# A change to a kernel

A Trainium2 kernel in Tile for eight cores. Each change is traced through the code before it is run; then its result is given, and at the end why.

## The inputs

From the reference program:

~~~python
kernel_name = 'mk_prb_d1_jaxref_r8_c9dc63'
_drawn_inputs = setup_float32
def setup_float32(seed: int=0):
    np.random.seed(seed)
    _w = jnp.asarray
    def _L0_attn_setup():
        import jax, jax.numpy as jnp
        import numpy as np
        HEADS = 16
        SCALE = 8.0
        EPS = 1e-12
        def _l2norm(t):
            n = jnp.sqrt(jnp.sum(t * t, axis=-1, keepdims=True))
            return t / jnp.maximum(n, EPS)
        key = jax.random.key(0)
        k0, k1, k2, k3, k4 = jax.random.split(key, 5)
        b, n, d = (1, 512, 128)
        w_scale = 1.0 / np.sqrt(d)
        return {'x': jax.random.normal(k0, (b, n, d), dtype=jnp.float32), 'Wq': jax.random.normal(k1, (d, d), dtype=jnp.float32) * w_scale, 'Wk': jax.random.normal(k2, (d, d), dtype=jnp.float32) * w_scale, 'Wv': jax.random.normal(k3, (d, d), dtype=jnp.float32) * w_scale, 'Wo': jax.random.normal(k4, (d, d), dtype=jnp.float32) * w_scale}
    _L0_attn_in = _L0_attn_setup()
    def _L0_ffn_setup():
        import jax, jax.numpy as jnp
        import numpy as np
        B, S, H, M, E, K = (4, 256, 128, 512, 8, 2)
        key = jax.random.key(0)
        ks = jax.random.split(key, 6)
        x = jax.random.normal(ks[0], (B, S, H), dtype=jnp.float32)
        Wr = jax.random.normal(ks[1], (E, H), dtype=jnp.float32) * (1.0 / np.sqrt(H))
        W1 = jax.random.normal(ks[2], (E, M, H), dtype=jnp.float32) * np.sqrt(2.0 / (H + M))
        b1 = jax.random.normal(ks[3], (E, M), dtype=jnp.float32) * 1e-06
        W2 = jax.random.normal(ks[4], (E, H, M), dtype=jnp.float32) * np.sqrt(2.0 / (H + M))
        b2 = jax.random.normal(ks[5], (E, H), dtype=jnp.float32) * 1e-06
        return {'x': x, 'Wr': Wr, 'W1': W1, 'b1': b1, 'W2': W2, 'b2': b2}
    _L0_ffn_in = _L0_ffn_setup()
    _d = {'L0_attn_x': _L0_attn_in['x'], 'L0_attn_Wq': _L0_attn_in['Wq'], 'L0_attn_Wk': _L0_attn_in['Wk'], 'L0_attn_Wv': _L0_attn_in['Wv'], 'L0_attn_Wo': _L0_attn_in['Wo'], 'L0_ffn_Wr': _L0_ffn_in['Wr'], 'L0_ffn_W1': _L0_ffn_in['W1'], 'L0_ffn_b1': _L0_ffn_in['b1'], 'L0_ffn_W2': _L0_ffn_in['W2'], 'L0_ffn_b2': _L0_ffn_in['b2']}
    _x0 = _d['L0_attn_x']
    _d['L0_attn_x'] = jax.random.normal(jax.random.fold_in(jax.random.key(0), 1), (16, 512, 128), dtype=_x0.dtype)
    del _x0
    return _d
def setup_float32(seed=0):
    import zlib
    import numpy as np
    out = dict(_drawn_inputs(seed))
    spreads = {}
    factors = {}
    for name, (base, spread) in spreads.items():
        noise = np.random.default_rng([zlib.crc32(name.encode()), seed]).standard_normal(out[name].shape)
        drawn = base * np.exp(spread * noise) if base else spread * noise
        out[name] = jnp.asarray(drawn.astype(out[name].dtype))
    for name, factor in factors.items():
        out[name] = (out[name] * factor).astype(out[name].dtype)
    return out
def setup_inputs():
    return {k: jnp.asarray(v).astype(jnp.bfloat16) for k, v in setup_float32(0).items()}
~~~

## The kernel

This version passes the check below. Lines that stand in the diff are not repeated here, as marked.

~~~python
# ... lines 1 to 13 stand in the diff
    return {"L0_attn_x": (("core_a", "core_b", "hbm"), None, None)}
def kernel(tc, ins, outs):
    nc = tc.nc
    x = ins["L0_attn_x"]
    W1, b1, W2, b2 = (ins["L0_ffn_" + n] for n in ("W1", "b1", "W2", "b2"))
    out = outs[0][:, :, :]
    with (
        tc.sbuf_pool(name="const", bufs=1) as cp,
        tc.sbuf_pool(name="work", bufs=2) as wp,
        tc.sbuf_pool(name="epool", bufs=5) as ep,
# ... lines 24 to 49 stand in the diff
        for i in range(2):
            nc.sync.dma_start_transpose(w1f[:, :, i * 2048:(i + 1) * 2048], W1r[i * 2048:(i + 1) * 2048])
            nc.sync.dma_start_transpose(w2f[:, :, i * 512:(i + 1) * 512], W2r[i * 512:(i + 1) * 512])
# ... lines 53 to 119 stand in the diff
        nc.scalar.copy(wall[:, 0:384], pw[:])
        stats(0)
        prs = []
        for i in range(2):
            pr = pu.tile([128, 2, 512], F32, name="pr", tag="u")
            for j in range(2):
                nc.tensor.matmul(pr[:, j, 0:384], lhsT=xT[:, i * 2 + j], rhs=wall[:, 0:384], start=True, stop=True)
            sq = wp.tile([128, 2, 256], F32, name="sq")
            nc.scalar.activation(sq[:], pr[:, :, 0:256], AF.Square)
            prs.append((pr, sq))
        def proj1(i):
            for j in range(2):
                t = 4 + i * 2 + j
# ... lines 133 to 250 stand in the diff
            for t in range(4):
                nc.tensor.transpose(pk[:, t], qk1[:, t, 128:256], ident[:])
# ... lines 253 to 296 stand in the diff
            nc.vector.reciprocal(gw[:, 0], gw[:, 0])
            nc.vector.tensor_tensor(gw[:, 1], gw[:, 1], gw[:, 0], op=ALU.mult)
            for k in range(2):
# ... lines 300 to 323 stand in the diff
                nc.tensor.transpose(pb[:, c], b1s[:, c * 128:(c + 1) * 128], ident[0:8, 0:8])
            nc.vector.tensor_copy(b1T[:], pb[:])
        def gate_T():
# ... lines 327 to 471 stand in the diff
~~~

## The check

Each version is built for the chip and then run in the instruction-level simulator with its race detector on. The run must end, and the outputs must be finite and agree with the reference within bounds. A version can fail by a data race, a semaphore race, a deadlock, NaN or inf, wrong values, a read of memory that it has not written, or a refusal by the build. The simulator fills memory that was never written with NaN and refuses most reads of bytes that still belong to an earlier tile. Tile gives a tile its slot at its first write; tiles of one tag take their slots in the order in which the code first writes them, while other ready work may be reordered; a deadlock over slots is found when the kernel is built.

## Change 1, to the kernel above

~~~diff
--- before.py
+++ after.py
@@ -1,13 +1,13 @@
 from concourse import mybir
 import concourse.bass as bass
 from concourse.masks import make_identity
-from concourse.kernels.custom_comms.mesh import tile_mesh_allgather_device
 BF = mybir.dt.bfloat16
 F32 = mybir.dt.float32
 U32 = mybir.dt.uint32
 AF = mybir.ActivationFunctionType
 ALU = mybir.AluOpType
 AX = mybir.AxisListType
+ET = mybir.EngineType
 CORES = [list(range(8))]
 CAP = 64
 def input_shard_spec():
@@ -24,26 +24,30 @@
         tc.psum_pool(name="pu", bufs=2) as pu,
         tc.psum_pool(name="pav", bufs=1) as pav,
         tc.psum_pool(name="pm", bufs=2) as pm,
-        tc.manual_schedule(engines={mybir.EngineType.PE, mybir.EngineType.Activation, mybir.EngineType.DVE}),
+        tc.manual_schedule(engines={ET.PE, ET.Activation, ET.DVE}),
     ):
-        x_sb = cp.tile([128, 8, 128], BF, name="x_sb")
-        xT = cp.tile([128, 8, 128], BF, name="xT")
-        w1T = cp.tile([128, 8, 4, 128], BF, name="w1T")
-        w2T = cp.tile([128, 4, 8, 128], BF, name="w2T")
-        wqkv = cp.tile([128, 3, 128], BF, name="wqkv")
-        wr = cp.tile([8, 128], BF, name="wr")
-        wo = cp.tile([128, 128], BF, name="wo")
-        b1s = cp.tile([8, 512], BF, name="b1s")
-        b2s = cp.tile([8, 128], BF, name="b2s")
+        def T(shape, dt, name):
+            return cp.tile(shape, dt, name=name)
+        x_sb = T([128, 8, 128], BF, "x_sb")
+        x2 = T([128, 4, 256], BF, "x2")
+        xT = T([128, 8, 128], BF, "xT")
+        w1T = T([128, 8, 4, 128], BF, "w1T")
+        w2T = T([128, 4, 8, 128], BF, "w2T")
+        wqkv = T([128, 3, 128], BF, "wqkv")
+        wr = T([8, 128], BF, "wr")
+        wo = T([128, 128], BF, "wo")
+        b1s = T([8, 512], BF, "b1s")
+        b2s = T([8, 128], BF, "b2s")
         xr = x.rearrange("b (t p) d -> p (b t) d", p=128)
         xTf = xT[:].rearrange("p t i -> p (t i)").unsqueeze(1)
-        for i, n in enumerate(("Wq", "Wk", "Wv")):
-            nc.scalar.dma_start(out=wqkv[:, i], in_=ins["L0_attn_" + n][:, :])
-        for b in range(2):
-            nc.sync.dma_start_transpose(xTf[:, :, b * 512:(b + 1) * 512], x[b])
-            nc.sync.dma_start(out=x_sb[:, b * 4:b * 4 + 4], in_=xr[:, b * 4:b * 4 + 4])
-            if b == 0:
-                nc.sync.dma_start(out=wr[:], in_=ins["L0_ffn_Wr"][:, :])
+        nc.scalar.dma_start(out=wqkv[:, 0], in_=ins["L0_attn_Wq"][:, :])
+        nc.scalar.dma_start(out=wqkv[:, 1], in_=ins["L0_attn_Wk"][:, :])
+        nc.sync.dma_start_transpose(xTf[:, :, 0:512], x[0])
+        nc.sync.dma_start(out=wqkv[:, 2], in_=ins["L0_attn_Wv"][:, :])
+        nc.sync.dma_start(out=x_sb[:, 0:4], in_=xr[:, 0:4])
+        nc.sync.dma_start_transpose(xTf[:, :, 512:1024], x[1])
+        nc.sync.dma_start(out=x_sb[:, 4:8], in_=xr[:, 4:8])
+        nc.sync.dma_start(out=wr[:], in_=ins["L0_ffn_Wr"][:, :])
         w1f = w1T[:].rearrange("p e c m -> p (e c m)").unsqueeze(1)
         w2f = w2T[:].rearrange("p c e h -> p c (e h)")
         W1r, W2r = W1.rearrange("e m h -> (e m) h"), W2.rearrange("e h m -> (e h) m")
@@ -53,67 +57,68 @@
         nc.sync.dma_start(out=b1s[:], in_=b1[:, :])
         nc.sync.dma_start(out=wo[:], in_=ins["L0_attn_Wo"][:, :])
         nc.sync.dma_start(out=b2s[:], in_=b2[:, :])
-        eps = cp.tile([128, 1], F32, name="eps")
+        nc.sync.dma_start(out=x2[:], in_=x.rearrange("b (t p k) d -> p (b t) (k d)", p=128, k=2))
+        eps = T([128, 1], F32, "eps")
         nc.gpsimd.memset(eps[:], 1e-5)
-        ident = cp.tile([128, 128], BF, name="ident")
+        ident = T([128, 128], BF, "ident")
         make_identity(nc, ident[:])
-        msk = cp.tile([128, 16], F32, name="msk")
+        msk = T([128, 16], F32, "msk")
         nc.gpsimd.memset(msk[:], 1.0)
         nc.gpsimd.affine_select(msk[:], msk[:], pattern=[[-8, 16]], compare_op=ALU.is_ge, fill=0.0, base=0, channel_multiplier=1)
         nc.gpsimd.affine_select(msk[:], msk[:], pattern=[[8, 16]], compare_op=ALU.is_ge, fill=0.0, base=7, channel_multiplier=-1)
-        va = cp.tile([128, 8, 16, 9], BF, name="va")
+        va = T([128, 8, 16, 9], BF, "va")
         for b in range(2):
             nc.gpsimd.memset(va[:, b * 4:b * 4 + 4, :, 8:9], 1.0)
-        tri = cp.tile([128, 128], BF, name="tri")
+        tri = T([128, 128], BF, "tri")
         nc.gpsimd.memset(tri[:], 1.0)
         nc.gpsimd.affine_select(tri[:], tri[:], pattern=[[1, 128]], compare_op=ALU.is_gt, fill=0.0, base=0, channel_multiplier=-1)
-        iota8 = cp.tile([128, 8], F32, name="iota8")
+        iota8 = T([128, 8], F32, "iota8")
         nc.gpsimd.iota(iota8[:], pattern=[[1, 8]], base=0, channel_multiplier=0, allow_small_or_imprecise_dtypes=True)
-        iotac = cp.tile([128, CAP, 8], BF, name="iotac")
-        nc.gpsimd.iota(iotac[:], pattern=[[1, CAP], [0, 8]], base=1, channel_multiplier=0, allow_small_or_imprecise_dtypes=True)
-        iota256 = cp.tile([128, 256], BF, name="iota256")
-        nc.gpsimd.iota(iota256[:], pattern=[[1, 256]], base=0, channel_multiplier=0, allow_small_or_imprecise_dtypes=True)
-        inf = cp.tile([128, 8, 8, 2], BF, name="inf")
+        iotac = T([128, CAP], BF, "iotac")
+        nc.gpsimd.iota(iotac[:], pattern=[[1, CAP]], base=1, channel_multiplier=0, allow_small_or_imprecise_dtypes=True)
+        iota256 = T([128, 256], BF, "iota256")
+        nc.gpsimd.iota(iota256[:], pattern=[[1, 2], [2, 128]], base=0, channel_multiplier=0, allow_small_or_imprecise_dtypes=True)
+        inf = T([128, 8, 8, 2], BF, "inf")
         for par in range(2):
             nc.gpsimd.iota(inf[:, par::2, :, 0], pattern=[[0, 4], [0, 8]], base=128 * par, channel_multiplier=1, allow_small_or_imprecise_dtypes=True)
-        wall = cp.tile([128, 400], BF, name="wall")
-        st = cp.tile([128, 8, 6], F32, name="st")
-        mv = cp.tile([128, 8, 2], F32, name="mv")
-        std = cp.tile([128, 8], F32, name="std")
-        stdx = cp.tile([128, 1], F32, name="stdx")
-        rstd = cp.tile([128, 8], F32, name="rstd")
-        fl = cp.tile([128, 8], F32, name="fl")
-        ss = cp.tile([128, 8, 32], F32, name="ss")
-        rin = cp.tile([128, 8, 32], F32, name="rin")
-        raw = cp.tile([128, 4, 384], F32, name="raw")
-        qx = cp.tile([128, 2, 16, 512], BF, name="qx")
-        qT = cp.tile([128, 2, 512], BF, name="qT")
-        kT = cp.tile([128, 2, 512], BF, name="kT")
-        lg = cp.tile([128, 8, 8], F32, name="lg")
-        b1T = cp.tile([128, 4, 8], F32, name="b1T")
-        cent = cp.tile([128, 128], BF, name="cent")
-        comb = cp.tile([128, 8, 4, 256], BF, name="comb")
-        y = cp.tile([128, 8, 4, 128], BF, name="y")
-        gT = cp.tile([8, 8, 128], BF, name="gT")
-        sinf = cp.tile([128, 8, 4, 2], F32, name="sinf")
-        xn = cp.tile([128, 8, 128], BF, name="xn")
-        disp = cp.tile([128, 8, CAP, 8], BF, name="disp")
-        xs = cp.tile([128, 8, 8, CAP], BF, name="xs")
-        o = cp.tile([128, 8, 16, 8], BF, name="o")
-        gateb = cp.tile([128, 8, 8], BF, name="gateb")
+        wall = T([128, 400], BF, "wall")
+        st = T([128, 8, 6], F32, "st")
+        mv = T([128, 8, 2], F32, "mv")
+        std = T([128, 4], F32, "std")
+        stdx = T([128, 1], F32, "stdx")
+        rstd = T([128, 8], F32, "rstd")
+        fl = T([128, 8], F32, "fl")
+        ss = T([128, 8, 33], F32, "ss")
+        rin = T([128, 8, 33], F32, "rin")
+        raw = T([128, 4, 384], F32, "raw")
+        qx = T([128, 2, 16, 512], BF, "qx")
+        qT = T([128, 2, 512], BF, "qT")
+        kT = T([128, 2, 512], BF, "kT")
+        lg = T([128, 8, 8], F32, "lg")
+        b1T = T([128, 4, 8], F32, "b1T")
+        cent = T([128, 128], BF, "cent")
+        comb = T([128, 8, 4, 256], BF, "comb")
+        y = T([128, 8, 4, 128], BF, "y")
+        gT = T([8, 4, 2, 128], BF, "gT")
+        sinf = T([128, 8, 4, 2], F32, "sinf")
+        xn = T([128, 8, 128], BF, "xn")
+        disp = T([128, 8, 8, CAP], BF, "disp")
+        xs = T([128, 8, 8, CAP], BF, "xs")
+        o = T([128, 8, 16, 8], BF, "o")
+        gateb = T([128, 8, 8], BF, "gateb")
+        own = [T([128, 256], BF, f"own{i}") for i in range(4)]
+        every = [T([128, 8, 256], BF, f"every{i}") for i in range(4)]
         def stats(b):
-            T = slice(b * 4, b * 4 + 4)
+            R = slice(b * 4, b * 4 + 4)
             for t in range(b * 4, b * 4 + 4):
                 nc.vector.bn_stats(st[:, t], x_sb[:, t])
             for t in range(b * 4, b * 4 + 4):
                 nc.vector.bn_aggr(mv[:, t], st[:, t])
-            nc.vector.tensor_scalar(fl[:, T], mv[:, T, 1], 1e-5, 1e-24, op0=ALU.add, op1=ALU.mult)
+            nc.vector.tensor_scalar(fl[:, R], mv[:, R, 1], 1e-5, 1e-24, op0=ALU.add, op1=ALU.mult)
         def floor(b):
-            T = slice(b * 4, b * 4 + 4)
-            nc.vector.tensor_tensor(ss[:, T], ss[:, T], fl[:, T].unsqueeze(2).to_broadcast([128, 4, 32]), op=ALU.max)
-        def v_evac(t, pr):
-            nc.scalar.activation(va[:, t, :, 0:8], pr.rearrange("p (h d) -> p h d", d=8), AF.Copy, scale=rstd[:, t:t + 1])
-        nc.scalar.activation(std[:, 0:1], eps[:], AF.Sqrt)
+            R = slice(b * 4, b * 4 + 4)
+            nc.vector.tensor_tensor(ss[:, R, 0:32], ss[:, R, 0:32], fl[:, R].unsqueeze(2).to_broadcast([128, 4, 32]), op=ALU.max)
+        nc.scalar.activation(stdx[:], eps[:], AF.Sqrt)
         nc.vector.tensor_scalar(cent[:], ident[:], -1.0 / 128.0, None, op0=ALU.add)
         pw = pm.tile([128, 384], F32, name="pw", tag="m")
         nc.tensor.matmul(pw[:], lhsT=cent[:], rhs=wqkv[:].rearrange("p a f -> p (a f)"), start=True, stop=True)
@@ -133,118 +138,114 @@
                 pr = pav.tile([128, 384], F32, name=f"prb{j}", tag=f"av{j}")
                 nc.tensor.matmul(pr[:], lhsT=xT[:, t], rhs=wall[:, 0:384], start=True, stop=True)
                 nc.scalar.copy(raw[:, t - 4], pr[:])
-        wrf = cp.tile([8, 128], F32, name="wrf")
-        wrm = cp.tile([8, 1], F32, name="wrm")
-        wrh = cp.tile([8, 2, 128], BF, name="wrh")
-        nc.vector.tensor_reduce(wrm[:], wr[:], op=ALU.add, axis=AX.X)
-        nc.vector.tensor_scalar(wrm[:], wrm[:], 1.0 / 128.0, None, op0=ALU.mult)
-        nc.vector.tensor_scalar(wrf[:], wr[:], wrm[:], None, op0=ALU.subtract)
-        nc.vector.tensor_copy(wrh[:, 0], wrf[:])
+        nc.scalar.activation(std[:], mv[:, 0:4, 1], AF.Sqrt, bias=eps[:])
         for i in range(2):
-            nc.vector.tensor_reduce(ss[:, 2 * i:2 * i + 2], prs[i][1][:].rearrange("p t (h d) -> p t h d", d=8), op=ALU.add, axis=AX.X)
+            nc.vector.tensor_reduce(ss[:, 2 * i:2 * i + 2, 0:32], prs[i][1][:].rearrange("p t (h d) -> p t h d", d=8), op=ALU.add, axis=AX.X)
         floor(0)
-        proj1(0)
-        nrm = cp.tile([128, 4, 32], F32, name="nrm")
-        nc.scalar.activation(nrm[:], ss[:, 0:4], AF.Sqrt)
-        nc.vector.tensor_tensor(wrh[:, 1], wrf[:], wrh[:, 0], op=ALU.subtract)
-        stats(1)
-        nc.scalar.activation(std[:], mv[:, :, 1], AF.Sqrt, bias=eps[:])
+        nrm = T([128, 4, 32], F32, "nrm")
+        nc.scalar.activation(nrm[:], ss[:, 0:4, 0:32], AF.Sqrt)
+        nc.vector.reciprocal(rstd[:, 0:4], std[:])
         nc.scalar.activation(stdx[:], eps[:], AF.Exp)
-        nc.vector.reciprocal(rin[:, 0:4], nrm[:])
+        nc.vector.reciprocal(rin[:, 0:4, 0:32], nrm[:])
         qk = wp.tile([128, 4, 256], BF, name="qk")
         for t in range(4):
             nc.vector.tensor_tensor(
                 qk[:, t].rearrange("p (h d) -> p h d", d=8),
                 prs[t // 2][0][:, t % 2, 0:256].rearrange("p (h d) -> p h d", d=8),
-                rin[:, t].unsqueeze(2).to_broadcast([128, 32, 8]), op=ALU.mult)
-        nc.vector.reciprocal(rstd[:], std[:])
-        proj1(1)
+                rin[:, t, 0:32].unsqueeze(2).to_broadcast([128, 32, 8]), op=ALU.mult)
+        proj1(0)
         for t in range(4):
-            v_evac(t, prs[t // 2][0][:, t % 2, 256:384])
+            nc.scalar.activation(va[:, t, :, 0:8], prs[t // 2][0][:, t % 2, 256:384].rearrange("p (h d) -> p h d", d=8), AF.Copy, scale=rstd[:, t:t + 1])
         pk = pm.tile([128, 4, 128], BF, name="pk", tag="m")
         pqq = pm.tile([128, 4, 128], BF, name="pqq", tag="m")
         for t in range(4):
             nc.tensor.transpose(pk[:, t], qk[:, t, 128:256], ident[:])
             nc.tensor.transpose(pqq[:, t], qk[:, t, 0:128], ident[:])
         nc.scalar.copy(kT[:, 0], pk[:].rearrange("p t i -> p (t i)"))
-        def q_mask(b, h):
-            nc.vector.tensor_scalar(qx[:, b, h], qT[:, b], msk[:, h:h + 1], None, op0=ALU.mult)
+        def masks(b, *hs):
+            for h in hs:
+                nc.vector.tensor_scalar(qx[:, b, h], qT[:, b], msk[:, h:h + 1], None, op0=ALU.mult)
         nc.vector.tensor_copy(qT[:, 0], pqq[:].rearrange("p t i -> p (t i)"))
-        for h in range(4):
-            q_mask(0, h)
+        masks(0, 0, 1, 2, 3)
+        proj1(1)
         def units():
-            r = []
-            for h in range(0, 16, 2):
-                r.append(([[(h + k, 2, 0), (h + k, 2, 1), (h + k, 2, 2), (h + k, 0, 0)] for k in range(2)],
-                          lambda E: E[:].rearrange("p g (n i) -> p g n i", n=4)[:, :, 2:4]))
-            for h in range(0, 16, 4):
-                r.append(([[(h + 2 * k, 1, 0), (h + 2 * k, 1, 1), (h + 2 * k + 1, 1, 0), (h + 2 * k + 1, 1, 1)] for k in range(2)],
-                          lambda E: E[:].rearrange("p g (n i) -> p g n i", n=4)[:, :, 1::2]))
-            for h in range(0, 16, 2):
-                r.append(([[(h + k, 3, j) for j in range(4)] for k in range(2)], lambda E: E[:, :, 384:512]))
+            dg = lambda h0, a: [(h0 + k, it, it) for k in range(4) for it in (a, a + 1)]
+            f1 = lambda h0: [(h0 + k, 1, 0) for k in range(8)]
+            f2 = [(h, it, jt) for h in range(16) for it, jt in ((2, 0), (2, 1), (3, 0), (3, 1), (3, 2))]
+            r = [dg(0, 0), dg(4, 0), f1(0), dg(8, 0), dg(12, 0), f1(8)]
+            ys = [f2[i * 8:i * 8 + 8] for i in range(10)]
+            xs_ = [dg(4 * i, 2) for i in range(4)]
+            for i in "xyyxyyyxyyxyyy":
+                r.append((xs_ if i == "x" else ys).pop(0))
             return r
         def qk_exp(b, unit):
-            halves, diag = unit
-            u = pu.tile([128, 2, 512], F32, name="u", tag="u")
-            for k in range(2):
-                for n, (h, it, jt) in enumerate(halves[k]):
-                    nc.tensor.matmul(u[:, k, n * 128:(n + 1) * 128], lhsT=kT[:, b, jt * 128:(jt + 1) * 128],
-                                     rhs=qx[:, b, h, it * 128:(it + 1) * 128], start=True, stop=True)
-            E = ep.tile([128, 2, 512], BF, name="E")
+            u = pu.tile([128, 8, 128], F32, name="u", tag="u")
+            for n, (h, it, jt) in enumerate(unit):
+                nc.tensor.matmul(u[:, n], lhsT=kT[:, b, jt * 128:(jt + 1) * 128], rhs=qx[:, b, h, it * 128:(it + 1) * 128], start=True, stop=True)
+            E = ep.tile([128, 8, 128], BF, name="E")
             nc.scalar.activation(E[:], u[:], AF.Exp, bias=-8.0, scale=8.0)
-            dv = diag(E)
-            nc.gpsimd.affine_select(dv, dv, pattern=[[0, n] for n in dv.shape[1:-1]] + [[1, 128]],
-                                    compare_op=ALU.is_ge, fill=0.0, base=0, channel_multiplier=-1)
+            if unit[0][1] == unit[0][2]:
+                nc.gpsimd.affine_select(E[:], E[:], pattern=[[0, 8], [1, 128]], compare_op=ALU.is_ge, fill=0.0, base=0, channel_multiplier=-1)
             return E
-        def av(b, unit, E, avt):
-            halves, _ = unit
-            for k in range(2):
-                for n, (h, it, jt) in enumerate(halves[k]):
-                    dst = avt[1][:, h] if it == 3 else avt[0][:, it, h]
-                    nc.tensor.matmul(dst, lhsT=E[:, k, n * 128:(n + 1) * 128], rhs=va[:, b * 4 + jt, h], start=(jt == 0), stop=(jt == it))
+        def av(b, un, E, avt):
+            for n, (h, it, jt) in enumerate(US[un]):
+                nc.tensor.matmul(avt[it // 2][:, it % 2, h], lhsT=E[:, n], rhs=va[:, b * 4 + jt, h],
+                                 start=(un in (0, 6) and n == 0), stop=(un in (5, 19) and n == 7))
+        US = units()
         def attn_loop(b, bg, first=None, tail=()):
-            avt = [pav.tile([128, 3, 16, 9], F32, name="avA", tag="av0"), pav.tile([128, 16, 9], F32, name="avB", tag="av1")]
-            us = units()
-            Es = {0: first or qk_exp(b, us[0])}
+            avt = [pav.tile([128, 2, 16, 9], F32, name=f"avt{i}", tag=f"av{i}") for i in range(2)]
+            Es = {0: first or qk_exp(b, US[0])}
+            if first is None:
+                masks(0, 4, 5, 6, 7)
             for n in range(20):
                 if n + 1 < 20:
-                    Es[n + 1] = qk_exp(b, us[n + 1])
+                    Es[n + 1] = qk_exp(b, US[n + 1])
                 for f in bg.get(n, ()):
                     f(avt) if f.__code__.co_argcount else f()
                 if n > 1:
-                    av(b, us[n - 2], Es.pop(n - 2), avt)
+                    av(b, n - 2, Es.pop(n - 2), avt)
             for n in (18, 19):
                 for f in tail[n - 18:n - 17]:
                     f()
-                av(b, us[n], Es.pop(n), avt)
+                av(b, n, Es.pop(n), avt)
             return avt
-        def attn_norm(b, its, avt):
-            for it in its:
-                a = avt[1][:] if it == 3 else avt[0][:, it]
-                rs = wp.tile([128, 16], F32, name="rs")
-                nc.vector.reciprocal(rs[:], a[:, :, 8])
-                nc.vector.tensor_tensor(o[:, b * 4 + it], a[:, :, 0:8], rs[:].unsqueeze(2).to_broadcast([128, 16, 8]), op=ALU.mult)
-        sq1 = cp.tile([128, 4, 256], F32, name="sq1")
-        qk1 = cp.tile([128, 4, 256], BF, name="qk1")
+        def attn_norm(b, tp, avt):
+            a = avt[tp]
+            rs = wp.tile([128, 2, 16], F32, name="rs")
+            nc.vector.reciprocal(rs[:], a[:, :, :, 8])
+            for k in range(2):
+                nc.vector.tensor_tensor(o[:, b * 4 + tp * 2 + k], a[:, k, :, 0:8], rs[:, k].unsqueeze(2).to_broadcast([128, 16, 8]), op=ALU.mult)
+        sq1 = T([128, 4, 256], F32, "sq1")
+        qk1 = T([128, 4, 256], BF, "qk1")
         def b1_square():
             for t in range(4):
                 nc.gpsimd.tensor_tensor(sq1[:, t], raw[:, t, 0:256], raw[:, t, 0:256], op=ALU.mult)
         def b1_reduce():
-            nc.vector.tensor_reduce(ss[:, 4:8], sq1[:].rearrange("p t (h d) -> p t h d", d=8), op=ALU.add, axis=AX.X)
+            nc.vector.tensor_reduce(ss[:, 4:8, 0:32], sq1[:].rearrange("p t (h d) -> p t h d", d=8), op=ALU.add, axis=AX.X)
+            nc.vector.tensor_scalar(ss[:, 4:8, 32], mv[:, 4:8, 1], 1e-5, None, op0=ALU.add)
             floor(1)
-        def b1_newton():
+        nops = []
+        def newton_ops():
             s, r = ss[:, 4:8], rin[:, 4:8]
-            h, t1 = (wp.tile([128, 4, 32], F32, name=n) for n in ("nh", "nt"))
-            nc.vector.tensor_scalar(r.bitcast(U32), s.bitcast(U32), 1, None, op0=ALU.logical_shift_right)
-            nc.vector.tensor_scalar(r.bitcast(U32), r.bitcast(U32), -1.0, float(0x5F3759DF), op0=ALU.mult, op1=ALU.add)
+            h, t1 = (wp.tile([128, 4, 33], F32, name=n) for n in ("nh", "nt"))
+            nops.append(lambda: nc.vector.tensor_scalar(r.bitcast(U32), s.bitcast(U32), 1, None, op0=ALU.logical_shift_right))
+            nops.append(lambda: nc.vector.tensor_scalar(r.bitcast(U32), r.bitcast(U32), -1.0, float(0x5F3759DF), op0=ALU.mult, op1=ALU.add))
             for _ in range(3):
-                nc.vector.tensor_tensor(t1[:], r, r, op=ALU.mult)
-                nc.vector.scalar_tensor_tensor(h[:], s, -0.5, t1[:], op0=ALU.mult, op1=ALU.mult)
-                nc.vector.scalar_tensor_tensor(r, h[:], 1.5, r, op0=ALU.add, op1=ALU.mult)
+                nops.append(lambda: nc.vector.tensor_tensor(t1[:], r, r, op=ALU.mult))
+                nops.append(lambda: nc.vector.scalar_tensor_tensor(h[:], s, -0.5, t1[:], op0=ALU.mult, op1=ALU.mult))
+                nops.append(lambda: nc.vector.scalar_tensor_tensor(r, h[:], 1.5, r, op0=ALU.add, op1=ALU.mult))
+            nops.append(lambda: nc.vector.tensor_copy(rstd[:, 4:8], rin[:, 4:8, 32]))
+        def newton():
+            if not nops:
+                newton_ops()
+            nops.pop(0)()
         def b1_scale():
             for t in range(4):
                 nc.gpsimd.tensor_tensor(qk1[:, t].rearrange("p (h d) -> p h d", d=8), raw[:, t, 0:256].rearrange("p (h d) -> p h d", d=8),
-                                        rin[:, 4 + t].unsqueeze(2).to_broadcast([128, 32, 8]), op=ALU.mult)
+                                        rin[:, 4 + t, 0:32].unsqueeze(2).to_broadcast([128, 32, 8]), op=ALU.mult)
+        def b1_v():
+            for t in range(4):
+                nc.gpsimd.tensor_scalar(va[:, 4 + t, :, 0:8], raw[:, t, 256:384].rearrange("p (h d) -> p h d", d=8), rstd[:, 4 + t:5 + t], None, op0=ALU.mult)
         def b1_xpose():
             pk = pm.tile([128, 4, 128], BF, name="pk", tag="m")
             pqq = pm.tile([128, 4, 128], BF, name="pqq", tag="m")
@@ -253,44 +254,49 @@
                 nc.tensor.transpose(pqq[:, t], qk1[:, t, 0:128], ident[:])
             nc.vector.tensor_copy(kT[:, 1], pk[:].rearrange("p t i -> p (t i)"))
             nc.vector.tensor_copy(qT[:, 1], pqq[:].rearrange("p t i -> p (t i)"))
-        def masks(b, *hs):
-            for h in hs:
-                q_mask(b, h)
-        def b1_v():
-            for t in range(4):
-                nc.gpsimd.tensor_scalar(va[:, 4 + t, :, 0:8], raw[:, t, 256:384].rearrange("p (h d) -> p h d", d=8), rstd[:, 4 + t:5 + t], None, op0=ALU.mult)
+        wrf = T([8, 128], F32, "wrf")
+        wrm = T([8, 1], F32, "wrm")
+        wrh = T([8, 2, 128], BF, "wrh")
         def router_w():
+            nc.vector.tensor_reduce(wrm[:], wr[:], op=ALU.add, axis=AX.X)
+            nc.vector.tensor_scalar(wrm[:], wrm[:], 1.0 / 128.0, None, op0=ALU.mult)
+            nc.vector.tensor_scalar(wrf[:], wr[:], wrm[:], None, op0=ALU.subtract)
+            nc.vector.tensor_copy(wrh[:, 0], wrf[:])
+            nc.vector.tensor_tensor(wrh[:, 1], wrf[:], wrh[:, 0], op=ALU.subtract)
+        def router_wT():
             pwr = pm.tile([128, 2, 8], BF, name="pwr", tag="m")
             for i in range(2):
                 nc.tensor.transpose(pwr[:, i], wrh[:, i], ident[0:8, 0:8])
             nc.vector.tensor_copy(wall[:, 384:400], pwr[:].rearrange("p a e -> p (a e)"))
-        mx = cp.tile([128, 8, 8], F32, name="mx")
-        ix = cp.tile([128, 8, 8], U32, name="ix")
-        ixf = cp.tile([128, 8, 2], F32, name="ixf")
-        gw = cp.tile([128, 2, 8], F32, name="gw")
-        ohs = [cp.tile([128, 8, 8], F32, name=f"oh{k}") for k in range(2)]
-        ohb = cp.tile([128, 8, 8], BF, name="ohb")
-        pos1 = cp.tile([128, 8, 8], BF, name="pos1")
+        mx = T([128, 8, 8], F32, "mx")
+        ix = T([128, 8, 8], U32, "ix")
+        ixf = T([128, 8, 2], F32, "ixf")
+        gw = T([128, 2, 8], F32, "gw")
+        ohs = [T([128, 8, 8], F32, f"oh{k}") for k in range(2)]
+        ohb = T([128, 8, 8], BF, "ohb")
+        pos1 = T([128, 8, 8], BF, "pos1")
         def router_logits():
             pl = pm.tile([128, 8, 16], F32, name="pl", tag="m")
             for t in range(8):
                 nc.tensor.matmul(pl[:, t], lhsT=xT[:, t], rhs=wall[:, 384:400], start=True, stop=True)
             nc.vector.tensor_reduce(lg[:], pl[:].rearrange("p t (a e) -> p t e a", a=2), op=ALU.add, axis=AX.X)
-            nc.vector.tensor_tensor(lg[:], lg[:], rstd[:].unsqueeze(2).to_broadcast([128, 8, 8]), op=ALU.mult)
+        def router_top():
             for t in range(8):
                 nc.vector.max(mx[:, t], lg[:, t])
             for t in range(8):
                 nc.vector.max_index(ix[:, t], mx[:, t], lg[:, t])
+            nc.vector.tensor_copy(ixf[:], ix[:, :, 0:2])
             nc.vector.tensor_tensor(gw[:, 1], mx[:, :, 1], mx[:, :, 0], op=ALU.subtract)
-        def router_pos():
-            nc.vector.tensor_copy(ixf[:], ix[:, :, 0:2])
             for k in range(2):
                 nc.vector.tensor_tensor(ohs[k][:], iota8[:].unsqueeze(1).to_broadcast([128, 8, 8]), ixf[:, :, k:k + 1].to_broadcast([128, 8, 8]), op=ALU.is_equal)
             nc.vector.tensor_tensor(ohb[:], ohs[0][:], ohs[1][:], op=ALU.add)
-            ppos = pm.tile([128, 8, 8], F32, name="ppos", tag="m")
-            nc.tensor.matmul(ppos[:].rearrange("p t e -> p (t e)"), lhsT=tri[:], rhs=ohb[:].rearrange("p t e -> p (t e)"), start=True, stop=True)
-            nc.vector.scalar_tensor_tensor(pos1[:], ppos[:], 1.0, ohb[:], op0=ALU.add, op1=ALU.mult)
+        pps = []
+        def router_pos():
+            pps.append(pm.tile([128, 8, 8], F32, name="ppos", tag="m"))
+            nc.tensor.matmul(pps[0][:].rearrange("p t e -> p (t e)"), lhsT=tri[:], rhs=ohb[:].rearrange("p t e -> p (t e)"), start=True, stop=True)
+            nc.vector.scalar_tensor_tensor(pos1[:], pps[0][:], 1.0, ohb[:], op0=ALU.add, op1=ALU.mult)
         def router_exp():
+            nc.vector.tensor_tensor(gw[:, 1], gw[:, 1], rstd[:], op=ALU.mult)
             nc.scalar.activation(gw[:, 1], gw[:, 1], AF.Exp)
         def router_gate():
             nc.vector.tensor_scalar(gw[:, 0], gw[:, 1], 1.0, None, op0=ALU.add)
@@ -300,24 +306,27 @@
                 nc.vector.tensor_tensor(ohs[k][:], ohs[k][:], gw[:, k].unsqueeze(2).to_broadcast([128, 8, 8]), op=ALU.mult)
             nc.vector.tensor_tensor(gateb[:], ohs[0][:], ohs[1][:], op=ALU.add)
             nc.vector.tensor_copy(inf[:, :, :, 1], gateb[:])
-        def xn_all():
-            for t in range(8):
+        def xn_some(*ts):
+            for t in ts:
                 nc.gpsimd.tensor_scalar(xn[:, t], x_sb[:, t], mv[:, t, 0:1], rstd[:, t:t + 1], op0=ALU.subtract, op1=ALU.mult)
         pds = {}
         def disp_build(t):
-            nc.vector.tensor_tensor(disp[:, t], iotac[:], pos1[:, t].unsqueeze(1).to_broadcast([128, CAP, 8]), op=ALU.is_equal)
+            nc.vector.tensor_tensor(disp[:, t], iotac[:].unsqueeze(1).to_broadcast([128, 8, CAP]), pos1[:, t].unsqueeze(2).to_broadcast([128, 8, CAP]), op=ALU.is_equal)
         def disp_mm(t):
-            pds[t] = pm.tile([128, CAP, 8], F32, name="pd", tag="m")
-            nc.tensor.matmul(pds[t][:].rearrange("p c e -> p (c e)"), lhsT=xn[:, t], rhs=disp[:, t].rearrange("p c e -> p (c e)"), start=True, stop=True)
+            pds[t] = pm.tile([128, 8, CAP], F32, name="pd", tag="m")
+            nc.tensor.matmul(pds[t][:].rearrange("p e c -> p (e c)"), lhsT=xn[:, t], rhs=disp[:, t].rearrange("p e c -> p (e c)"), start=True, stop=True)
         def disp_evac(t):
-            nc.vector.tensor_copy(xs[:, :, t], pds.pop(t)[:].rearrange("p c e -> p e c"))
-        def info():
-            pi = pm.tile([128, 8, 4, 2], F32, name="pi", tag="m")
-            for par in range(2):
-                for e in range(8):
-                    for tp in range(4):
-                        nc.tensor.matmul(pi[64 * par:64 * par + 64, e, tp], lhsT=disp[:, 2 * tp + par, :, e], rhs=inf[:, 2 * tp + par, e], start=True, stop=True, tile_position=(0, 64 * par))
-            nc.vector.tensor_copy(sinf[:], pi[:])
+            nc.vector.tensor_copy(xs[:, :, t], pds.pop(t)[:])
+        pis = []
+        def info(par, half):
+            if not pis:
+                pis.append(pm.tile([128, 8, 4, 2], F32, name="pi", tag="m"))
+            pi = pis[0]
+            for e in range(4 * half, 4 * half + 4):
+                for tp in range(4):
+                    nc.tensor.matmul(pi[64 * par:64 * par + 64, e, tp], lhsT=disp[:, 2 * tp + par, e], rhs=inf[:, 2 * tp + par, e], start=True, stop=True, tile_position=(0, 64 * par))
+            if (par, half) == (1, 1):
+                nc.vector.tensor_copy(sinf[:], pi[:])
         def b1_bias():
             pb = pm.tile([128, 4, 8], BF, name="pb", tag="m")
             for c in range(4):
@@ -327,145 +336,111 @@
             pg = pm.tile([8, 8, 128], BF, name="pg", tag="m")
             for t in range(8):
                 nc.tensor.transpose(pg[:, t], gateb[:, t], ident[:])
-            nc.vector.tensor_copy(gT[:], pg[:])
-        def comb_build(tp):
-            for e in range(8):
+            for k in range(2):
+                nc.vector.tensor_copy(gT[:, :, k].rearrange("e t (a q) -> e t a q", a=2), pg[:].rearrange("e (t a) (q k) -> e t a q k", a=2, k=2)[:, :, :, :, k])
+        def comb_build(tp, *es):
+            for e in es or range(8):
                 nc.vector.tensor_scalar(comb[:, e, tp], iota256[:], sinf[:, e, tp, 0:1], None, op0=ALU.is_equal)
-        hbs = {}
+        hbs, pys = {}, {}
         def up(e, cc):
             if cc == 0:
                 hbs[e] = wp.tile([128, 4, 512], BF, name="hb", bufs=3)
             u = pu.tile([128, 2, 512], F32, name="u2", tag="u")
             for ci in range(2):
-                c = cc * 2 + ci
-                nc.tensor.matmul(u[:, ci], lhsT=w1T[:, e, c], rhs=xs[:, e].rearrange("p t c -> p (t c)"), start=True, stop=True)
+                nc.tensor.matmul(u[:, ci], lhsT=w1T[:, e, cc * 2 + ci], rhs=xs[:, e].rearrange("p t c -> p (t c)"), start=True, stop=True)
             for ci in range(2):
                 c = cc * 2 + ci
                 nc.scalar.activation(hbs[e][:, c], u[:, ci], AF.Gelu, bias=b1T[:, c, e:e + 1])
-        pys = {}
         def down(e, half):
             if half == 0:
                 pys[e] = pm.tile([128, 4, 128], F32, name="py", tag="m")
-            py, hb = pys[e], hbs[e]
             for tp in (2 * half, 2 * half + 1):
                 for c in range(4):
-                    nc.tensor.matmul(py[:, tp], lhsT=hb[:, c, tp * 128:(tp + 1) * 128], rhs=w2T[:, c, e], start=(c == 0), stop=(c == 3))
+                    nc.tensor.matmul(pys[e][:, tp], lhsT=hbs[e][:, c, tp * 128:(tp + 1) * 128], rhs=w2T[:, c, e], start=(c == 0), stop=(c == 3))
             if half == 1:
-                nc.vector.tensor_tensor(y[:, e], py[:], sinf[:, e, :, 1:2].to_broadcast([128, 4, 128]), op=ALU.mult)
-        def combine(pf, i, t):
-            nc.tensor.matmul(pf[:, i], lhsT=gT[:, t], rhs=b2s[:], start=(i == 0), stop=False)
+                nc.vector.tensor_tensor(y[:, e], pys[e][:], sinf[:, e, :, 1:2].to_broadcast([128, 4, 128]), op=ALU.mult)
+        oTs, pfs = {}, {}
+        def o_xpose(g, pool, tag):
+            po = pool.tile([128, 2, 128], BF, name="po", tag=tag)
+            for i in range(2):
+                nc.tensor.transpose(po[:, i], o[:, 2 * g + i].rearrange("p h d -> p (h d)"), ident[:])
+            oTs[g] = wp.tile([128, 2, 128], BF, name="oT")
+            for k in range(2):
+                nc.vector.tensor_copy(oTs[g][:, k].rearrange("f (a q) -> f a q", a=2), po[:].rearrange("f a (q k) -> f a q k", k=2)[:, :, :, k])
+        def combine(g, k):
+            if k == 0:
+                pfs[g] = pm.tile([128, 2, 128], F32, name="pf", tag="m")
+            nc.tensor.matmul(pfs[g][:, k], lhsT=gT[:, g, k], rhs=b2s[:], start=(k == 0), stop=False)
             for e in range(8):
-                nc.tensor.matmul(pf[:, i], lhsT=comb[:, e, t // 2, (t % 2) * 128:(t % 2) * 128 + 128], rhs=y[:, e, t // 2], start=False, stop=False)
-        def o_xpose(b, its, pool, tag):
-            po = pool.tile([128, len(its), 128], BF, name="po", tag=tag)
-            for i, it in enumerate(its):
-                nc.tensor.transpose(po[:, i], o[:, b * 4 + it].rearrange("p h d -> p (h d)"), ident[:])
-            oT = wp.tile([128, len(its), 128], BF, name="oT")
-            nc.vector.tensor_copy(oT[:], po[:])
-            return oT
-        def wo_mm(pf, i, oT):
-            nc.tensor.matmul(pf[:, i], lhsT=oT[:, i], rhs=wo[:], start=False, stop=(i == pf.shape[1] - 1))
-        def add_x(pf, b, its, own):
-            n = len(its)
-            nc.vector.tensor_tensor(own[:], pf[:].rearrange("p t d -> p (t d)"), x_sb[:, b * 4 + its[0]:b * 4 + its[0] + n].rearrange("p t d -> p (t d)"), op=ALU.add)
-        def send(k):
-            b, its = pieces[k]
-            cc.remote_dma_broadcast_einops(every[k][:], own[k][:], remote_sem=cc.sems[k], repeat="R p f -> S p R f")
-            cc.wait_inc(cc.sems[k], 16, acquire=[every[k][:]])
-            ov = out.rearrange("(r b) (t p) d -> b t p r d", b=2, p=128)[b]
-            for i, it in enumerate(its):
-                nc.sync.dma_start(out=ov[it], in_=every[k][:].rearrange("p r (t d) -> p t r d", d=128)[:, i])
-        pieces = [(0, (0, 1, 2, 3)), (1, (0, 1, 2)), (1, (3,))]
-        own = [cp.tile([128, len(p[1]) * 128], BF, name=f"own{i}") for i, p in enumerate(pieces)]
-        every = [cp.tile([128, 8, len(p[1]) * 128], BF, name=f"every{i}") for i, p in enumerate(pieces)]
+                nc.tensor.matmul(pfs[g][:, k], lhsT=comb[:, e, g, k * 128:(k + 1) * 128], rhs=y[:, e, g], start=False, stop=False)
+        def finish(g):
+            for k in range(2):
+                nc.tensor.matmul(pfs[g][:, k], lhsT=oTs[g][:, k], rhs=wo[:], start=False, stop=(k == 1))
+            nc.vector.tensor_tensor(own[g][:], pfs[g][:].rearrange("p k d -> p (k d)"), x2[:, g], op=ALU.add)
+            cc.remote_dma_broadcast_einops(every[g][:], own[g][:], remote_sem=cc.sems[g], repeat="R p f -> S p R f")
+            cc.wait_inc(cc.sems[g], 16, acquire=[every[g][:]])
+            nc.sync.dma_start(out=out.rearrange("(r b) (t p k) d -> b t p r (k d)", b=2, p=128, k=2)[g // 2][g % 2], in_=every[g][:])
         P = lambda f, *a: (lambda: f(*a))
         bg0 = {
-            0: [b1_square, xn_all, P(masks, 0, 4, 5, 6, 7), router_w],
-            1: [P(masks, 0, 8, 9, 10, 11), router_logits],
-            2: [P(masks, 0, 12, 13, 14, 15), router_pos],
-            3: [router_exp, b1_bias, P(disp_build, 0)],
-            4: [P(disp_build, 1)],
-            5: [P(disp_mm, 0), b1_reduce],
-            6: [P(disp_mm, 1), P(disp_evac, 0), P(disp_build, 2)],
-            7: [P(disp_mm, 2), P(disp_evac, 1), P(disp_build, 3)],
-            8: [P(disp_mm, 3), P(disp_evac, 2), P(disp_build, 4)],
-            9: [P(disp_mm, 4), P(disp_evac, 3), P(disp_build, 5)],
-            10: [P(disp_mm, 5), P(disp_evac, 4), P(disp_build, 6)],
-            11: [P(disp_mm, 6), P(disp_evac, 5), P(disp_build, 7)],
-            12: [P(disp_mm, 7), P(disp_evac, 6)],
-            13: [P(disp_evac, 7), router_gate],
-            14: [b1_newton, b1_scale, b1_v],
-            15: [info],
-            17: [gate_T],
-            18: [P(comb_build, 0)],
+            0: [b1_square, P(xn_some, 0, 1, 2, 3), P(masks, 0, 8, 9, 10, 11), router_w],
+            1: [P(masks, 0, 12, 13, 14, 15), router_wT, P(stats, 1)],
+            2: [router_logits],
+            3: [router_top, b1_reduce],
+            4: [newton, b1_bias],
+            5: [router_pos, newton, P(disp_build, 0)],
+            6: [newton, P(disp_build, 1), newton],
+            7: [P(disp_mm, 0), P(disp_build, 2), newton],
+            8: [P(disp_mm, 1), P(disp_evac, 0), newton, P(disp_build, 3), newton],
+            9: [P(disp_mm, 2), P(disp_evac, 1), newton, P(disp_build, 4), newton],
+            10: [P(disp_mm, 3), P(disp_evac, 2), newton, P(disp_build, 5), newton],
+            11: [P(disp_evac, 3), newton, P(xn_some, 4, 5, 6, 7), P(disp_build, 6)],
+            12: [router_exp, P(disp_build, 7), P(disp_mm, 4)],
+            13: [P(disp_mm, 5), P(disp_evac, 4), router_gate],
+            14: [P(disp_mm, 6), P(disp_evac, 5), b1_scale],
+            15: [P(disp_mm, 7), P(disp_evac, 6), b1_v],
+            16: [P(info, 0, 0), P(disp_evac, 7)],
+            17: [P(info, 0, 1)],
+            18: [P(info, 1, 0)],
+            19: [P(info, 1, 1)],
         }
         avt0 = attn_loop(0, bg0, tail=(P(up, 0, 0), P(up, 0, 1)))
-        attn_norm(0, range(4), avt0)
-        for k in range(3):
-            nc.vector.tensor_copy(every[k][:, 0, 0:1], (o[:, 3, 15, 7:8], w1T[:, 7, 3, 127:128], w2T[:, 3, 7, 127:128])[k])
+        for tp in range(2):
+            attn_norm(0, tp, avt0)
+        for k in range(4):
+            nc.vector.tensor_copy(every[k][:, 0, 0:1], (o[:, 3, 15, 7:8], o[:, 3, 15, 7:8], w1T[:, 7, 3, 127:128], w2T[:, 3, 7, 127:128])[k])
         first1 = None
-        for e in range(1, 9):
-            if e == 8:
-                first1 = qk_exp(1, units()[0])
-                down(7, 0)
-                down(7, 1)
-                break
-            for cc2 in range(2):
-                up(e, cc2)
-                down(e - 1, cc2)
+        for e in range(1, 8):
+            for c2 in range(2):
+                up(e, c2)
+                down(e - 1, c2)
             if e == 1:
                 b1_xpose()
+            if e == 2:
+                gate_T()
             if e >= 2:
                 masks(1, *range((e - 2) * 3, min(16, (e - 2) * 3 + 3)))
-            if e in (3, 5):
-                comb_build((e - 1) // 2)
-        oTs = {}
-        pf0 = []
-        def fin0_a():
-            pf0.append(pm.tile([128, 4, 128], F32, name="pf", tag="m"))
-        def fin0_end():
-            for i in range(4):
-                wo_mm(pf0[0], i, oTs[0])
-            add_x(pf0[0], *pieces[0], own[0])
-            send(0)
-        def fin0_o():
-            oTs[0] = o_xpose(0, (0, 1, 2, 3), pm, "m")
-        pf1 = []
-        def fin1_a():
-            pf1.append(pm.tile([128, 3, 128], F32, name="pf", tag="m"))
-            pf1.append(pm.tile([128, 1, 128], F32, name="pf", tag="m"))
-        def norm1(avt):
-            attn_norm(1, (0, 1, 2), avt)
-        def fin1_o():
-            oTs[1] = o_xpose(1, (0, 1, 2), pav, "av0")
-        def fin1_end():
-            for i in range(3):
-                wo_mm(pf1[0], i, oTs[1])
-            add_x(pf1[0], *pieces[1], own[1])
-            send(1)
-        def comb_at(lst, k, i, t):
-            return lambda: combine(lst[k], i, t)
-        bg1 = {
-            0: [fin0_o, P(comb_build, 3), lambda: masks(1, 15)],
-            1: [fin0_a, comb_at(pf0, 0, 0, 0)],
-            2: [comb_at(pf0, 0, 1, 1)],
-            3: [comb_at(pf0, 0, 2, 2)],
-            4: [comb_at(pf0, 0, 3, 3)],
-            5: [fin0_end],
-            7: [fin1_a, comb_at(pf1, 0, 0, 4)],
-            9: [comb_at(pf1, 0, 1, 5)],
-            10: [comb_at(pf1, 0, 2, 6)],
-            12: [comb_at(pf1, 1, 0, 7)],
-            14: [norm1],
-            15: [fin1_o],
-            16: [fin1_end],
-        }
-        cce = tc.collective(replica_groups=CORES, shared_outs=[t[:] for t in every], sems=3)
-        cc = cce.__enter__()
-        avt1 = attn_loop(1, bg1, first=first1)
-        attn_norm(1, (3,), avt1)
-        oT2 = o_xpose(1, (3,), pav, "av0")
-        wo_mm(pf1[1], 0, oT2)
-        add_x(pf1[1], *pieces[2], own[2])
-        send(2)
-        cce.__exit__(None, None, None)
+            if e >= 3:
+                comb_build((e - 3) // 2, *range(4 * ((e - 3) % 2), 4 * ((e - 3) % 2) + 4))
+        first1 = qk_exp(1, US[0])
+        down(7, 0)
+        down(7, 1)
+        with tc.collective(replica_groups=CORES, shared_outs=[t[:] for t in every], sems=4) as cc:
+            bg1 = {
+                0: [P(o_xpose, 0, pm, "m"), P(comb_build, 2, 4, 5, 6, 7)],
+                1: [P(combine, 0, 0), P(comb_build, 3)],
+                2: [P(combine, 0, 1)],
+                3: [P(finish, 0), P(o_xpose, 1, pm, "m")],
+                4: [P(combine, 1, 0)],
+                5: [P(combine, 1, 1)],
+                6: [P(finish, 1)],
+                8: [P(combine, 2, 0), lambda a: attn_norm(1, 0, a)],
+                9: [P(o_xpose, 2, pav, "av0")],
+                10: [P(combine, 2, 1)],
+                11: [P(finish, 2)],
+                13: [P(combine, 3, 0)],
+                15: [P(combine, 3, 1)],
+            }
+            avt1 = attn_loop(1, bg1, first=first1)
+            attn_norm(1, 1, avt1)
+            o_xpose(3, pav, "av0")
+            finish(3)
~~~

### Trace

1. Hunks in order.
 - Imports: an unused-looking import goes, `ET` arrives. `T(...)` wraps `cp.tile`.
 - Loads reordered; new `x2` [128,4,256].
 - Tiles: `iotac` [128,CAP], `iota256` with a new pattern, `std` [128,4], `ss`/`rin` last dim 33, `gT` [8,4,2,128], `disp` [128,8,8,CAP], four `own`/`every`.
 - Batch-0 `rstd` is made alone; batch-1 `rstd` comes from the Newton ops, now split one call at a time.
 - Attention units reordered; `avt` is two tiles [128,2,16,9]; one start per tile.
 - Router split; gate difference scaled by `rstd` later. `info`, `comb_build` split.
 - Output cut into four groups g of 256 tokens, token 2q+k; four semaphores; collective as a `with`.

2. Units. `r` holds `dg(0,0), dg(4,0), f1(0), dg(8,0), dg(12,0), f1(8)`, six units. The string "xyyxyyyxyyxyyy" has 14 letters, 4 x and 10 y. `f2` has 16*5 = 80 entries, exactly ten units of 8. Total 20, as `range(20)` needs. Each unit fills `u` [128,8,128] F32, 4096 bytes, two banks, four 128-column blocks each.

3. Is causal masking applied to the right units? The test is `unit[0][1] == unit[0][2]`. Only `dg` units have it==jt, and all eight of their entries do; `f1` and `f2` have jt<it throughout. The pattern [[0,8],[1,128]] keeps i >= p with keys on partitions. Correct.

4. Accumulation bits. `start=(un in (0, 6) and n == 0)`. Units 0 to 5 touch it 0 and 1, hence `avt[0]`; units 6 to 19 touch it 2 and 3, hence `avt[1]`. Each tile is 288*4 = 1152 bytes, one bank. The Trainium skill's PSUM page says a first matmul clears the bits of the whole bank on its quadrants, later ones overwrite where the bit is clear and add where set, and groups so sharing a bank need disjoint columns. The (it%2, h) slices are disjoint 9-column runs, all M=128. Middle case: h=0, it=2 has jt 2 written in unit 6 (overwrite), then jt 0 and 1 from the first y unit (add). The order of jt does not matter. No second start hits either bank while it accumulates, since tags av0 and av1 are separate slots.

5. Is `avt[0]` complete when `attn_norm(1, 0, a)` runs at n=8? At n=7 the loop issues `av(b, 5, ...)`, the last unit for it<2, with stop. At n=8 the background runs before `av(b, 6, ...)`. Complete. `lambda a:` has argcount 1, so it receives `avt`. At n=9 `po` takes tag av0 after those DVE reads; nothing uses `avt[0]` again. The last `po` on av0 comes after the first has been copied.

6. Masks before use. Batch 0: heads 0-3 before the loop, 4-7 after unit 0 and before unit 1 (heads 4-7). Unit 2 uses heads 0-7. Unit 3 (heads 8-11) is issued at n=2, after bg0[0]; unit 4 (12-15) at n=3, after bg0[1]. Batch 1: e=2 gives 0-2, up to e=7 giving 15; all precede `first1`. Closed.

7. Newton. Ops: 2 + 3*3 + 1 = 12. Calls: n4 1, n5 1, n6 2, n7 1, n8 2, n9 2, n10 2, n11 1 = 12. The last pop writes `rstd[:, 4:8]` just before `P(xn_some, 4, 5, 6, 7)`. `ss[:,4:8,0:32]` comes from the reduce, column 32 from `mv`+1e-5 at n=3, after `stats(1)` at n=1. Column 32 of rows 0:4 is never written: is it read? `nrm` and the reciprocal use 0:32, Newton uses rows 4:8. No unwritten read. `router_exp` reads all of `rstd` at n=12; `b1_scale` (14) and `b1_v` (15) follow.

8. Router. Ranking unscaled logits is unchanged because rstd is positive per token; the difference is multiplied by `rstd` before Exp. `wrh` is written at n=0, transposed at n=1, `wall[:,384:400]` read at n=2. `ohb` at n=3 precedes `ppos` at n=5.

9. Dispatch layout. `disp[:, t]` is [e,c], compared with 1..64; `pd` [128,8,64] is 2048 bytes, one bank; `xs[:, :, t]` is [128,8,64]. `info` uses `disp[:, 2*tp+par, e]`, [128,64]. All eight builds end at n=12, and `inf[...,1]` is written at n=13, before `info` at n=16. `sinf` is copied after (1,1), n=19; first read is `down(0, ...)`.

10. Tag m, two slots. pwr, pl, pb, ppos, pd0 and so on: at n=16 `pi` needs pd6's slot, evacuated at n=15; `pd7` is evacuated at 16. `pi` keeps one slot until n=19 and nothing else is requested. In the expert loop, `pk`/`pqq` follow py0's evacuation. In loop 1: py7, po0, pf0, po1, pf1, pf2, pf3. po1 needs po0 copied; pf1 needs pf0, read in `finish(0)` at n=3; pf2 needs po1; pf3 needs pf1, read at n=6. No cycle. `E` has at most four live of five.

11. Token permutation. `iota256` position k*128+q holds k+2q, so `comb` block k gives row q = token 2q+k. `gT`: source token 128a+2q+k lands at a*64+q, consistent. `oTs` uses the same split. `x2` and the output view use (t p k). All five agree. `b1_bias`, `comb` order: tp0 at e=3,4, tp1 at 5,6, tp2 half at 7, rest at bg1[0], tp3 at bg1[1] before `combine(3, ...)` at n=13.

12. Is the two-level iota pattern on a flat [128,256] operand legal? The count is 2*128 = 256, matching the elements. Whether the builder wants equal dims is not stated; the Trainium skill does not say. This stays open as a small risk.

13. `pf` start: only k=0 of the bias starts; k=1 columns find clear bits and overwrite. Stop at k=1 of `finish`. `combine(g, 0)` and `combine(g, 1)` write disjoint halves of a 1 KiB tile, and the other m tile is a different bank.

14. Collective. Each g has its own `cc.sems[g]`, one broadcast and one `wait_inc` of 16, so no increments mix. All cores send 0,1,2,3 in that order. `every[k]` gets a write from each of o, o, w1T, w2T before the `with`, and all four are in `shared_outs`, tying the weight transposes to a point before remote traffic. The output DMA follows the acquire.

15. Space. `every` stays 16384 bytes per partition and `own` 2048; x2 adds 2048, iotac drops 896. The tiles sum to about 185 KB, below 208 KiB. PSUM: 4 + 2 + 2 = 8 banks.

16. Moved ahead: batch-0 `std` reads `mv[:,0:4]` after `stats(0)`; `prb` slots are released by the `raw` copies before `avt`'s first write; `pr` slots by the qk multiplies and the `va` activations, all ahead of unit 0.

17. Weighing. No certain fault was found. The riskiest new access is the single-start accumulation, closed by disjoint columns and `start=(un in (0, 6) and n == 0)`; the remaining doubt is the iota pattern shape. The forecast is a pass.

Verdict before the run: it passes the check (chance of passing: 83 in 100).

### Result

The version passed the check.

## Why change 1 passed

A near version read memory that it had not written, or went out of bounds:

~~~text
concourse.bass_interp.WorkerFailure: Worker process crashed during simulation: 1 (exit code 1), 2 (exit code 1), 3 (exit code 1), 4 (exit code 1), 5 (exit code 1), 6 (exit code 1), 7 (exit code 1), 8 (exit code 1)
Worker 1 raised RuntimeError: Attempt to read data for sbuf tensor qx_176 (id: 35) accessed memory that's uninitialized
(The other workers' errors are in this exception's `raised`, and on stderr.)
~~~

From that version to this one:

~~~diff
--- before.py
+++ after.py
@@ -196,4 +196,6 @@
             avt = [pav.tile([128, 2, 16, 9], F32, name=f"avt{i}", tag=f"av{i}") for i in range(2)]
             Es = {0: first or qk_exp(b, US[0])}
+            if first is None:
+                masks(0, 4, 5, 6, 7)
             for n in range(20):
                 if n + 1 < 20:
@@ -381,7 +383,7 @@
         P = lambda f, *a: (lambda: f(*a))
         bg0 = {
-            0: [b1_square, P(xn_some, 0, 1, 2, 3), P(masks, 0, 4, 5, 6, 7), router_w],
-            1: [P(masks, 0, 8, 9, 10, 11), router_wT, P(stats, 1)],
-            2: [P(masks, 0, 12, 13, 14, 15), router_logits],
+            0: [b1_square, P(xn_some, 0, 1, 2, 3), P(masks, 0, 8, 9, 10, 11), router_w],
+            1: [P(masks, 0, 12, 13, 14, 15), router_wT, P(stats, 1)],
+            2: [router_logits],
             3: [router_top, b1_reduce],
             4: [newton, b1_bias],
@@ -427,5 +429,5 @@
                 0: [P(o_xpose, 0, pm, "m"), P(comb_build, 2, 4, 5, 6, 7)],
                 1: [P(combine, 0, 0), P(comb_build, 3)],
-                2: [P(combine, 0, 1), P(masks, 1, 15)],
+                2: [P(combine, 0, 1)],
                 3: [P(finish, 0), P(o_xpose, 1, pm, "m")],
                 4: [P(combine, 1, 0)],
~~~

The likeliest place to break was the first reads of `qx`. The new units take more heads: `dg(0, 0)` reads heads 0 to 3 and `dg(4, 0)` heads 4 to 7. `attn_loop` issues `qk_exp(b, US[n + 1])` before the background of step n, so unit 1 comes ahead of `bg0[0]`. Before the loop, only `masks(0, 0, 1, 2, 3)` has run. The lines `if first is None:` and `masks(0, 4, 5, 6, 7)` write the other four heads between units 0 and 1. Heads 8 to 11 then come at step 0 for unit 3, issued at step 2, and 12 to 15 at step 1 for unit 4, issued at step 3.

The near version kept `P(masks, 0, 4, 5, 6, 7)` in `bg0[0]`, behind unit 1. Its message names `qx` as uninitialized; the instruction is not named, but in the printed order unit 1's matmuls are the only reads of `qx` that come ahead of their writes. Its `P(masks, 1, 15)` was redundant, since e = 7 already writes head 15.

The rule, from the code and the message: a tile region must be written earlier in program order than its read. The old units took two heads each at the start, so unit 1 read heads 2 and 3, and heads 4 and 5 waited for unit 2, after `bg0[0]`.

The trace in hindsight. The forecast was right. Step 6 decided it: "4-7 after unit 0 and before unit 1" is the order that the near version lacked. The last step instead ranked the single-start accumulation as the riskiest access; step 4's argument for it holds. The recounts agree: 20 units, 12 Newton operations and 12 calls, eight PSUM banks, and about 184,900 bytes of tiles before padding. Step 12 left the two-level iota on a flat operand open; the pass settles that the build accepts it and that the values are right in the simulator. The version has not been shown run on a chip.

To carry over. When a change regroups which heads each software-pipelined unit reads, list for every unit the step that issues it, including the one-unit lookahead, against the step that first writes each head's tile slice.
